# A change to a kernel

A Trainium2 kernel in raw Bass. Each change is traced through the code before it is run; then its result is given, and at the end why.

## The inputs

The reference program's inputs, by name, type and shape:

~~~text
x: float32 [16, 128, 128]
ctx_1024: float32 [16, 128, 128]
L0_attn_Wq: float32 [128, 128]
L0_attn_bq: float32 [128]
L0_attn_Wk: float32 [128, 128]
L0_attn_bk: float32 [128]
L0_attn_Wv: float32 [128, 128]
L0_attn_bv: float32 [128]
L0_attn_Wo: float32 [128, 128]
L0_attn_bo: float32 [128]
L0_attn_rel_k: float32 [41, 8]
L0_attn_rel_v: float32 [41, 8]
L0_xattn_Wq: float32 [128, 128]
L0_xattn_bq: float32 [128]
L0_xattn_Wk: float32 [128, 128]
L0_xattn_bk: float32 [128]
L0_xattn_Wv: float32 [128, 128]
L0_xattn_bv: float32 [128]
L0_xattn_Wo: float32 [128, 128]
L0_xattn_bo: float32 [128]
L0_ffn_router_w: float32 [128, 8]
L0_ffn_router_b: float32 [8]
L0_ffn_sw1: float32 [128, 256]
L0_ffn_sb1: float32 [256]
L0_ffn_sw2: float32 [256, 128]
L0_ffn_sb2: float32 [128]
L0_ffn_rw1: float32 [8, 128, 256]
L0_ffn_rb1: float32 [8, 256]
L0_ffn_rw2: float32 [8, 256, 128]
L0_ffn_rb2: float32 [8, 128]
~~~

## The kernel

This version passes the check below. Parts that the changes do not touch are left out, as marked.

~~~python
import concourse.bass as bass
from concourse import mybir
from contextlib import ExitStack
F32 = mybir.dt.float32
BF16 = mybir.dt.bfloat16
U32 = mybir.dt.uint32
ACT = mybir.ActivationFunctionType
ALU = mybir.AluOpType
AXIS = mybir.AxisListType
P = 128
S = 128
E = 128
H = 16
HD = E // H
MAX_REL = 20
NREL = 2 * MAX_REL + 1
NB = 4
T = NB * S
HB = H * NB
HB_TILE = 8
TILE = HB_TILE * S
NT = HB // HB_TILE
BANK = 512
NQ = 4
QD = P // NQ
HQ = H // NQ
NEXP = 8
TOP_K = 2
HID = 256
NF = HID // P
NPC = 3
WIN = 2 * S - 1
WPAD = 256
EPS = 1e-5
SCALE = float(HD) ** -0.5
MASKED = -1.0e30
Q_PART = [0, 1, 2, 0, 1, 0]
K_PART = [0, 1, 0, 1, 0, 2]
NC = len(Q_PART)
KD = NC * HD
KZ = 65
NSH = 3
KD2 = KZ + NSH
def runs(parts):
    out = []
    for c, p in enumerate(parts):
        if out and out[-1][1] + out[-1][2] == p and out[-1][0] + out[-1][2] == c:
            out[-1][2] += 1
        else:
            out.append([c, p, 1])
    return out
PERIOD = 97.0
DUE = (
# ... lines 54 to 76 left out
F_STEPS = {"xT", "q", "k", "v", "m", "pv", "w2", "pvT", "w2T", "XT", "o", "cT", "ck", "cv", "x1T", "cq", "cm",
           "cpv", "cpvT", "cXT", "co", "x2T", "r", "g", "dn"}
S_STEPS = {"bias", "p1", "p2", "c1", "c2", "up"}
def build(nc, x, ctx, sw, cw, rel_k, rel_v, router_w, router_b, sw1, sb1, sw2, sb2,
          rw1, rb1, rw2, rb2, rel_ext, spread, out):
    NCH = x.shape[0] // NB
# ... lines 83 to 86 left out
    ORDER = [(c, DUE[n][0], DUE[n][1]) for _, c, n in timed]
    F_USES = [s for s in ORDER if s[1] in F_STEPS]
    S_USES = [s for s in ORDER if s[1] in S_STEPS]
    F_USE = {s: n for n, s in enumerate(F_USES)}
    S_USE = {s: n for n, s in enumerate(S_USES)}
    REST_USES = [[s for s in ORDER if s[1] in k] for k in (("q", "cq"), ("k", "ck"))]
    TR_LAST = {"xT": "v", "cT": "cv", "x1T": "cq", "XT": "o", "cXT": "co"}
    TR_USES = [s for s in ORDER if s[1] in TR_LAST]
    OT_USES = [s for s in ORDER if s[1] in ("pv", "cpv")]
    st = ExitStack()
    with st:
        def sb(name, shape, dt=F32):
            return st.enter_context(nc.sbuf_tensor(name, shape, dt))
        def sem(name):
            return st.enter_context(nc.semaphore(name))
        ident = sb("ident", [P, P])
# ... lines 103 to 105 left out
        bcol = sb("bcol", [P, NQ])
        brow = sb("brow", [P, 4, E])
# ... lines 108 to 113 left out
        tri = sb("tri", [P, NEXP, NEXP])
        epst = sb("epst", [P, NB])
        halfm = sb("halfm", [P, NB])
        RK = sb("RK", [KZ, WPAD], BF16)
        RV = sb("RV", [P, QD, NQ, HD])
        xin = [sb(f"xin{i}", [P, NB, E]) for i in range(2)]
        cin = sb("cin", [P, NB, E])
        TR = [sb(f"TR{i}", [P, T]) for i in range(2)]
        x2T = sb("x2T", [P, T])
        part = [sb(f"part{i}", [P, 3, T], BF16) for i in range(3)]
        rest = [sb(f"rest{i}", [P, T]) for i in range(2)]
        QS = [sb(f"QS{i}", [KD2, HB * S], BF16) for i in range(2)]
        KS = [sb(f"KS{i}", [KD2, HB * S], BF16) for i in range(2)]
        VA = [sb(f"VA{i}", [P, NB, H, HD + 1]) for i in range(2)]
        ST = sb("ST", [P, HB * S])
        PC = sb("PC", [P, NPC, TILE])
        MX = [sb(f"MX{i}", [P, HB * NQ]) for i in range(2)]
        NM = [sb(f"NM{i}", [P, 2, QD]) for i in range(2)]
        NR = [sb(f"NR{i}", [P, 2, QD]) for i in range(2)]
        MP = [sb(f"MP{i}", [P, NSH, 2, QD], BF16) for i in range(2)]
        OT = sb("OT", [P, 2 * BANK])
        OW = sb("OW", [P, H * S])
        X = [sb(f"X{i}", [P, NB, H, HD + 1]) for i in range(2)]
        Y = sb("Y", [P, NB, E])
# ... lines 138 to 150 left out
        HT = [sb(f"HT{i}", [P, NF, T]) for i in range(2)]
        wnat = OT[:, 0:8 * P].rearrange("p (w i) -> p w i", w=8)
        relx = OW[0:HD, 0:WPAD]
        relr = OW[0:HD, WPAD:2 * WPAD]
        relp = OW[0:HD, 2 * WPAD:2 * WPAD + 3 * WPAD // 2].bitcast(BF16).rearrange("d (p w) -> d p w", p=3)
        brows = OW[0:NQ, 4 * WPAD:4 * WPAD + E]
        rv_nat = PC[:, 0, :].rearrange("p (a j d) -> p a j d", a=NQ, j=QD)
        cmp_, cmp2 = (Y[:, 2 * i:2 * i + 2, :].rearrange("p b (r e j) -> p (b r) e j", e=NEXP, j=NEXP) for i in range(2))
        rank = sb("rank", [P, NB, NEXP])
        ps_s = [st.enter_context(nc.psum_tensor(f"ps_s{i}", [P, TILE], F32)) for i in range(2)]
        ps_f = [st.enter_context(nc.psum_tensor(f"ps_f{i}", [P, BANK], F32)) for i in range(4)]
        ld_w = sem("ld_w")
        ld_e = sem("ld_e")
        ld_rel = sem("ld_rel")
        ext_done = sem("ext_done")
# ... lines 166 to 168 left out
        ld_x = sem("ld_x")
        ld_c = sem("ld_c")
        c_pool = sem("c_pool")
        c_stk = sem("c_stk")
        c_dve = sem("c_dve")
        rel_step = sem("rel_step")
        wt_ps = sem("wt_ps")
        wt_sb = sem("wt_sb")
        spread_out = sem("spread_out")
        s_full = sem("s_full")
        f_full = sem("f_full")
        T_ready = {k: sem(f"{k}_ready") for k in ("xT", "x1T", "x2T", "cT", "XT", "cXT")}
# ... lines 181 to 183 left out
        low_ready = {k: sem(f"low_{k}") for k in ("q", "k", "ck", "cq")}
# ... lines 185 to 190 left out
        mp_step = [sem(f"mp_step{i}") for i in range(2)]
        shifted = [sem(f"shifted{i}") for i in range(2)]
        sc_ready = sem("sc_ready")
        pr_ready = [sem(f"pr_ready{i}") for i in range(2)]
        ot_ready = [sem(f"ot_ready{i}") for i in range(2)]
        ow_ready = sem("ow_ready")
        xu_ready = [sem(f"xu_ready{i}") for i in range(2)]
# ... lines 198 to 212 left out
        ht_ready = sem("ht_ready")
        dn_done = sem("dn_done")
        stored = sem("stored")
        AB = {"q": 0, "k": 0, "ck": 1, "cq": 1}
        def released(s):
            ch, what, t = s
            return {
# ... lines 220 to 232 left out
                "dn": lambda: (dn_done, (NEXP + 1) * ch + t + 1),
                "bias": lambda: (bias_ready, NT * ch + t + 1), "p1": lambda: (mx_ready[0], NT * ch + t + 1),
                "p2": lambda: (sc_ready, NT * ch + t + 1), "c1": lambda: (mx_ready[1], NT * ch + t + 1),
                "c2": lambda: (pr_ready[1], NT * ch + t + 1), "up": lambda: (ht_ready, (NEXP + 1) * ch + t + 1),
            }[what]()
        R_STEPS = 9
        def take_f(pe, s):
            n = F_USE[s]
            if n >= 4:
                pe.wait_ge(*released(F_USES[n - 4]))
            return ps_f[n % 4]
        def take_s(pe, s):
            n = S_USE[s]
            if n >= 2:
                pe.wait_ge(*released(S_USES[n - 2]))
            return ps_s[n % 2]
        def done_f(e, s):
            e.wait_ge(f_full, F_USE[s] + 1)
            return ps_f[F_USE[s] % 4]
        def transposed(s):
            return TR[TR_USES.index(s) % 2]
        def done_s(e, s):
            e.wait_ge(s_full, S_USE[s] + 1)
            return ps_s[S_USE[s] % 2]
        block = st.enter_context(nc.Block())
        N_W = 8 + 4 + 4
        N_E = 10
        q_runs, k_runs = runs(Q_PART), runs(K_PART)
        N_RUNS = {"q": len(q_runs), "k": len(k_runs), "ck": len(k_runs), "cq": len(q_runs)}
        SLOT = {"q": 0, "k": 1, "ck": 2, "cq": 3}
        @block.sync
        def _(sp):
            def load_x(ch):
                if ch >= 2:
                    sp.wait_ge(y_ready[0], ch - 1)
                sp.dma_start(xin[ch % 2][:, :, :], xv[ch]).then_inc(ld_x, 16)
            def load_c(ch):
                if ch:
                    done_f(sp, (ch - 1, "cT", 0))
                sp.dma_start(cin[:, :, :], cv[ch]).then_inc(ld_c, 16)
            load_x(0)
            for i, (w, _) in enumerate(sw + cw):
                sp.dma_start(wnat[:, i, :], w).then_inc(ld_w, 16)
            for i, b in enumerate([sw[0][1], sw[1][1], cw[0][1], cw[1][1]]):
                sp.dma_start(brows[i:i + 1, :].rearrange("o (d h) -> o d h", h=H), b.rearrange("(o h d) -> o d h", o=1, h=H),
                             allow_slow_non_contiguous=True).then_inc(ld_w, 16)
            for i, b in enumerate([sw[2][1], sw[3][1], cw[2][1], cw[3][1]]):
                sp.dma_start(brow[:, i, :], b.rearrange("(o e) -> o e", o=1).broadcast_to([P, E])).then_inc(ld_w, 16)
            sp.dma_start(relx[:, S - 1 - MAX_REL:S + MAX_REL], rel_k.rearrange("r d -> d r"),
                         allow_slow_non_contiguous=True).then_inc(ld_rel, 16)
            load_c(0)
            sp.wait_ge(rel_step, 4)
            sp.wait_ge(c_stk, 7)
            for c in range(NC):
                sp.dma_start(RK[c * HD:(c + 1) * HD, :], relp[:, K_PART[c], :]).then_inc(ld_rk, 16)
            def load_relative_values():
                n_end = S - 1 - MAX_REL
                sp.dma_start(rel_ext[n_end:S + MAX_REL, :], rel_v).then_inc(ext_done, 16)
                sp.dma_start(rel_ext[0:n_end, :], rel_v[0:1, :].broadcast_to([n_end, HD])).then_inc(ext_done, 16)
                sp.dma_start(rel_ext[S + MAX_REL:WIN, :],
                             rel_v[NREL - 1:NREL, :].broadcast_to([n_end, HD])).then_inc(ext_done, 16)
                sp.wait_ge(ext_done, 48)
                win = bass.AP(rel_ext.tensor, 0, [[HD, P], [HD, S], [1, HD]])
                sp.dma_start(rv_nat.rearrange("p a j d -> p (a j) d"), win).then_inc(ld_rv, 16)
            def load_experts():
                sp.dma_start(rb_row[:, :], router_b.rearrange("(o e) -> o e", o=1).broadcast_to([P, NEXP])).then_inc(ld_e, 16)
                sp.dma_start(hb[:, 0:NEXP, :], rb1.rearrange("e (f p) -> p e f", p=P),
                             allow_slow_non_contiguous=True).then_inc(ld_e, 16)
                sp.dma_start(hb[:, NEXP, :], sb1.rearrange("(f p) -> p f", p=P),
                             allow_slow_non_contiguous=True).then_inc(ld_e, 16)
                sp.dma_start(ob[0:NEXP, :], rb2).then_inc(ld_e, 16)
                sp.dma_start(ob[NEXP:NEXP + 1, :], sb2.rearrange("(o e) -> o e", o=1)).then_inc(ld_e, 16)
                sp.dma_start(w1[:, 0:NEXP, :], rw1.rearrange("e d h -> d e h")).then_inc(ld_e, 16)
                sp.dma_start(w1[:, NEXP, :], sw1).then_inc(ld_e, 16)
                sp.dma_start(w2[:, 0:NEXP, :, :].rearrange("p e f d -> p (e f) d"),
                             rw2.rearrange("e (f p) d -> p (e f) d", p=P)).then_inc(ld_e, 16)
                sp.dma_start(w2[:, NEXP, :, :], sw2.rearrange("(f p) d -> p f d", p=P)).then_inc(ld_e, 16)
                sp.dma_start(wr[:, :], router_w).then_inc(ld_e, 16)
            def stack(ch, what):
                sp.wait_ge(low_ready[what], ch + 1)
                n = 4 * ch + SLOT[what]
                sp.dma_start(spread[n].rearrange("e p t -> p e t"),
                             part[min(SLOT[what], 2)][:, :, :]).then_inc(spread_out, 16)
                stack.count += 1
                sp.wait_ge(spread_out, 16 * stack.count)
                a = AB[what]
                if ch:
                    done_s(sp, (ch - 1, "c2" if a else "p2", NT - 1))
                dst, rr = (QS[a], q_runs) if what in ("q", "cq") else (KS[a], k_runs)
                rows = spread[n].rearrange("e (d h) t -> (e d) (h t)", h=H)
                for c, p, n_ in rr:
                    sp.dma_start(dst[c * HD:(c + n_) * HD, :],
                                 rows[p * HD:(p + n_) * HD, :]).then_inc(stacked[what], 16)
            stack.count = 0
            def shifts(ch, a):
                sp.wait_ge(mp_step[a], 4 * ch + 4)
                for p in range(NSH):
                    for f in range(2):
                        dst = QS[a][KZ + p:KZ + p + 1, f * P * QD:(f + 1) * P * QD]
                        sp.dma_start(dst.rearrange("o (r i) -> o r i", i=QD), MP[a][:, p, f, :]).then_inc(shifted[a], 16)
            for ch, what, t in ORDER:
                if what == "xT" and ch + 1 < NCH:
                    load_x(ch + 1)
                elif what in SLOT:
                    stack(ch, what)
                    if ch == 0 and what == "k":
                        load_relative_values()
                        load_experts()
# ... lines 341 to 349 left out
        def _(g):
            nc.gpsimd.memset(ident[:, :], 0.0).then_inc(c_pool, 1)
            g.wait_ge(c_pool, 1)
            nc.gpsimd.affine_select(out=ident[:, :], in_=ident[:, :], compare_op=ALU.not_equal, fill=1.0,
                                    base=0, pattern=[[-1, P]], channel_multiplier=1).then_inc(c_pool, 1)
            for a in range(2):
                nc.gpsimd.memset(QS[a][0:KD2, :].bitcast(F32), 0.0).then_inc(c_stk, 1)
                nc.gpsimd.memset(KS[a][0:KZ, :].bitcast(F32), 0.0).then_inc(c_stk, 1)
            nc.gpsimd.memset(RK[0:KZ, :], 0.0).then_inc(c_stk, 1)
            g.wait_ge(c_stk, 5)
            for a in range(2):
                nc.gpsimd.memset(KS[a][64:KD2, :], 1.0).then_inc(c_stk, 1)
            g.wait_ge(c_stk, 7)
            nc.gpsimd.memset(maskT[:, :, :], 0.0).then_inc(c_pool, 1)
            nc.gpsimd.memset(tri[:, :, :], 1.0).then_inc(c_pool, 1)
            g.wait_ge(c_pool, 4)
            nc.gpsimd.affine_select(out=maskT[:, :, :], in_=maskT[:, :, :], compare_op=ALU.is_ge, fill=MASKED,
                                    base=0, pattern=[[0, 1], [1, S]], channel_multiplier=-1).then_inc(c_pool, 1)
            nc.gpsimd.affine_select(out=tri[:, :, :], in_=tri[:, :, :], compare_op=ALU.is_gt, fill=0.0,
                                    base=0, pattern=[[1, NEXP], [-1, NEXP]], channel_multiplier=0).then_inc(c_pool, 1)
            nc.gpsimd.tensor_copy(identb[:, :], ident[:, :]).then_inc(c_pool, 1)
            nc.gpsimd.memset(epst[:, :], EPS).then_inc(c_pool, 1)
            nc.gpsimd.memset(halfm[:, :], -0.5).then_inc(c_pool, 1)
            g.wait_ge(c_pool, 9)
            g.wait_ge(ld_w, 16 * N_W)
            for ch, what, t in ORDER:
                if what in SLOT:
                    i, r = min(SLOT[what], 2), rest[int(what in ("k", "ck"))]
                    g.wait_ge(rest_ready[what], ch + 1)
                    nc.gpsimd.tensor_copy(part[i][:, 1, :], r[:, :]).then_inc(mid_ready[what], 1)
                    g.wait_ge(mid_ready[what], ch + 1)
                    nc.gpsimd.tensor_tensor(part[i][:, 2, :], r[:, :], part[i][:, 1, :],
                                            ALU.subtract).then_inc(low_ready[what], 1)
                elif what in ("xT", "x1T"):
                    a = int(what == "x1T")
                    r = x1 if a else xin[ch % 2]
                    done_f(g, (ch, what, 0))
                    nc.gpsimd.tensor_tensor(r[:, :, :], r[:, :, :],
                                            brow[:, 2 * a + 1:2 * a + 2, :].broadcast_to([P, NB, E]),
                                            ALU.add).then_inc(res_ready[a], 1)
                elif what == "m" and ch == 0:
                    g.wait_ge(ld_rv, 16)
                    nc.gpsimd.tensor_copy(RV[:, :, :, :], rv_nat.rearrange("p a j d -> p j a d")).then_inc(rv_ready, 1)
                elif what in ("o", "co", "fln"):
                    k = ["o", "co", "fln"].index(what)
                    g.wait_ge(mv_ready[k], ch + 1)
                    nc.gpsimd.tensor_tensor(ve[k][:, :], mv[k][:, :, 1], epst[:, :], ALU.add).then_inc(ve_ready[k], 1)
                    g.wait_ge(ve_ready[k], ch + 1)
                    nc.gpsimd.tensor_tensor(rstd[k][:, :], ve[k][:, :], halfm[:, :], ALU.pow).then_inc(rstd_ready[k], 1)
        @block.tensor
        def _(pe):
            pe.wait_ge(c_pool, 9)
            pe.wait_ge(ld_w, 16 * N_W)
            for i in range(8):
                nc.tensor.transpose(ps_s[i // 4][:, (i % 4) * P:(i % 4 + 1) * P], wnat[:, i, :],
                                    ident[:, :]).then_inc(wt_ps, 1)
            nc.tensor.transpose(ps_f[3][:, 0:NQ], brows, ident[0:NQ, 0:NQ]).then_inc(wt_ps, 1)
            pe.wait_ge(wt_sb, 5)
            pe.wait_ge(c_dve, 5)
            pe.wait_ge(c_stk, 7)
            def transposes(s, src):
                ps = take_f(pe, s)
                for b in range(NB):
                    last = nc.tensor.transpose(ps[:, b * S:(b + 1) * S], src(b), ident[:, :])
                last.then_inc(f_full, 1)
            def project(s, w, src):
                ps = take_f(pe, s)
                nc.tensor.matmul(ps[:, :], wT[:, w, :], src[:, :], start=True, stop=True).then_inc(f_full, 1)
            def rows(s, w, src):
                ps = take_f(pe, s)
                for b in range(NB):
                    last = nc.tensor.matmul(ps[:, b * E:(b + 1) * E], src[:, b * S:(b + 1) * S], wT[:, w, :],
                                            start=True, stop=True)
                last.then_inc(f_full, 1)
            def scores(s, a, kd, masked):
                ps, t = take_s(pe, s), s[2]
                for half in range(2):
                    if masked:
                        nc.tensor.matmul(ps[:, half * BANK:(half + 1) * BANK], identb[:, :],
                                         maskT[:, :, :].broadcast_to([P, 4, S]), start=True, stop=False,
                                         skip_group_check=True)
                    for j in range(4):
                        c = (t * HB_TILE + half * 4 + j) * S
                        o = (half * 4 + j) * S
                        last = nc.tensor.matmul(ps[:, o:o + S], KS[a][0:kd, c:c + S], QS[a][0:kd, c:c + S],
                                                start=not masked and j == 0, stop=j == 3, skip_group_check=True)
                last.then_inc(s_full, 1)
            def maxima(s, a):
                pe.wait_ge(mx_ready[a], NT * (s[0] + 1))
                ps = take_f(pe, s)
                for f in range(2):
                    last = nc.tensor.transpose(ps[:, f * P:(f + 1) * P], MX[a][:, f * P:(f + 1) * P], ident[:, :])
                last.then_inc(f_full, 1)
            def values(s, a, prob_of):
                ps = take_f(pe, s)
                for j in range(HQ):
                    for b in range(NB):
                        h = HQ * s[2] + j
                        last = nc.tensor.matmul(ps[b * QD:b * QD + HD + 1, j * S:(j + 1) * S], VA[a][:, b, h, :],
                                                prob_of(h, b), start=j == 0, stop=j == HQ - 1,
                                                tile_position=(0, b * QD), skip_group_check=True)
                last.then_inc(f_full, 1)
            def to_tokens(s, src):
                ps = take_f(pe, s)
                for j in range(HQ):
                    last = nc.tensor.transpose(ps[:, j * P:(j + 1) * P], src(HQ * s[2] + j), ident[:, :])
                last.then_inc(f_full, 1)
# ... lines 457 to 460 left out
            for s in ORDER:
# ... lines 462 to 498 left out
                    last.then_inc(s_full, 1)
                elif what == "p1":
                    if t == 0:
                        pe.wait_ge(stacked["k"], 16 * N_RUNS["k"] * (ch + 1))
                    scores(s, 0, KZ, False)
                elif what in ("m", "cm"):
                    maxima(s, int(what == "cm"))
                elif what == "p2":
                    if t == 0:
                        pe.wait_ge(shifted[0], 16 * 2 * NSH * (ch + 1))
                    scores(s, 0, KD2, False)
                elif what == "c1":
                    if t == 0:
                        pe.wait_ge(stacked["ck"], 16 * N_RUNS["ck"] * (ch + 1))
                        pe.wait_ge(stacked["cq"], 16 * N_RUNS["cq"] * (ch + 1))
                    scores(s, 1, KZ, True)
                elif what == "c2":
                    if t == 0:
                        pe.wait_ge(shifted[1], 16 * 2 * NSH * (ch + 1))
                    scores(s, 1, KD2, True)
                elif what in ("pv", "cpv"):
                    a = int(what == "cpv")
                    pe.wait_ge(va_ready[a], ch + 1)
                    pe.wait_ge(pr_ready[a], NT * ch + 2 * t + 2)
                    values(s, a, (lambda h, b: pc_h[:, (NT * ch + h // 2) % NPC, h % 2, b, :]) if a else (lambda h, b: st_h[:, h, b, :]))
                elif what == "w2":
                    pe.wait_ge(pr_ready[0], NT * (ch + 1))
                    if t == 0:
                        pe.wait_ge(rv_ready, 1)
# ... lines 528 to 536 left out
                    last.then_inc(f_full, 1)
                elif what in ("pvT", "cpvT"):
                    pe.wait_ge(ot_ready[int(what == "cpvT")], NQ * ch + t + 1)
                    to_tokens(s, lambda h: OT[:, h % (2 * HQ) * S:(h % (2 * HQ) + 1) * S])
                elif what == "w2T":
                    pe.wait_ge(ow_ready, NQ * (ch + 1))
                    to_tokens(s, lambda h: OW[:, h * S:(h + 1) * S])
# ... lines 544 to 586 left out
                    last.then_inc(f_full, 1)
        @block.scalar
        def _(act):
            for i in range(2):
                act.wait_ge(wt_ps, 4 * (i + 1))
                src = ps_s[i][:, 0:BANK].rearrange("p (w o) -> p w o", w=4)
                nc.scalar.copy(wT[:, 4 * i:4 * i + 2, :].rearrange("p w (d h) -> p w d h", h=H),
                               src[:, 0:2, :].rearrange("p w (h d) -> p w d h", h=H)).then_inc(wt_sb, 1)
                nc.scalar.copy(wT[:, 4 * i + 2:4 * i + 4, :], src[:, 2:4, :]).then_inc(wt_sb, 1)
            act.wait_ge(wt_ps, 9)
            nc.scalar.copy(bcol[:, :], ps_f[3][:, 0:NQ]).then_inc(wt_sb, 1)
            act.wait_ge(wt_sb, 5)
            for s in ORDER:
                ch, what, t = s
                if what in ("xT", "x1T", "x2T", "cT", "XT", "cXT"):
# ... lines 602 to 605 left out
                    if what != "x2T" and TR_USES.index(s) >= 2:
                        c_, w_, _ = TR_USES[TR_USES.index(s) - 2]
                        done_f(act, (c_, TR_LAST[w_], 0))
                    nc.scalar.copy(dst[:, :], ps[:, :]).then_inc(T_ready[what], 1)
                elif what in SLOT:
                    ps = done_f(act, s)
# ... lines 612 to 626 left out
                elif what == "p2":
                    act.wait_ge(sc_ready, NT * ch + t + 1)
                    w = ST[:, t * TILE:(t + 1) * TILE]
                    nc.scalar.activation(w, w, ACT.Exp, scale=SCALE).then_inc(pr_ready[0], 1)
                elif what == "c2":
                    ps = done_s(act, s)
                    n = NT * ch + t
                    if n == 0:
                        act.wait_ge(rv_ready, 1)
                    if n >= NPC:
                        c_, t_ = divmod(n - NPC, NT)
                        done_f(act, (c_, "cpv", t_ // 2))
                    nc.scalar.activation(PC[:, n % NPC, :], ps[:, :], ACT.Exp, scale=SCALE).then_inc(pr_ready[1], 1)
                elif what in ("pv", "cpv"):
                    ps = done_f(act, s)
                    n = OT_USES.index(s)
                    if n >= 2:
                        c_, w_, t_ = OT_USES[n - 2]
                        done_f(act, (c_, w_ + "T", t_))
                    nc.scalar.copy(OT[:, t % 2 * BANK:(t % 2 + 1) * BANK], ps[:, :]).then_inc(ot_ready[int(what == "cpv")], 1)
                elif what == "w2":
                    ps = done_f(act, s)
                    if ch:
# ... lines 650 to 664 left out
                elif what == "up":
# ... lines 666 to 671 left out
                    for f in range(NF):
                        last = nc.scalar.activation(HT[n % 2][:, f, :], ps[:, f * T:(f + 1) * T], ACT.Gelu,
                                                    bias=hb[:, e, f:f + 1])
                    last.then_inc(ht_ready, 1)
        @block.vector
        def _(v):
            for a in range(2):
                nc.vector.memset(VA[a][:, :, :, HD:HD + 1], 1.0).then_inc(c_dve, 1)
            nc.vector.memset(gw[:, :, :], 0.0).then_inc(c_dve, 1)
            v.wait_ge(c_dve, 3)
            nc.vector.memset(gw[:, :, NEXP:NEXP + 1], 1.0).then_inc(c_dve, 1)
            for i in range(4):
                if i == 3:
                    v.wait_ge(wt_sb, 5)
                last = nc.vector.memset(ps_f[i][:, :], 0.0)
            last.then_inc(c_dve, 1)
            v.wait_ge(ld_rel, 16)
            n_end = S - 1 - MAX_REL
            nc.vector.tensor_copy(relx[:, 0:n_end], relx[:, n_end:n_end + 1].broadcast_to([HD, n_end]))
            nc.vector.tensor_copy(relx[:, S + MAX_REL:WPAD],
                                  relx[:, S + MAX_REL - 1:S + MAX_REL].broadcast_to([HD, WPAD - S - MAX_REL])).then_inc(c_dve, 1)
            v.wait_ge(c_dve, 6)
            nc.vector.tensor_copy(relp[:, 0, :], relx).then_inc(rel_step, 1)
            v.wait_ge(rel_step, 1)
            nc.vector.tensor_tensor(relr, relx, relp[:, 0, :], ALU.subtract).then_inc(rel_step, 1)
            v.wait_ge(rel_step, 2)
            nc.vector.tensor_copy(relp[:, 1, :], relr).then_inc(rel_step, 1)
            v.wait_ge(rel_step, 3)
            nc.vector.tensor_tensor(relp[:, 2, :], relr, relp[:, 1, :], ALU.subtract).then_inc(rel_step, 1)
            v.wait_ge(ld_w, 16 * N_W)
            v.wait_ge(wt_sb, 5)
            def flat(a):
                return a[:, :, :].rearrange("p b e -> p (b e)")
            def statistics(k, ch, y):
                for b in range(NB):
                    last = nc.vector.bn_stats(stats[k][:, b, :], y[:, b, :])
                last.then_inc(st_ready[k], 1)
                v.wait_ge(st_ready[k], ch + 1)
                for b in range(NB):
                    last = nc.vector.bn_aggr(mv[k][:, b, :], stats[k][:, b, :])
                last.then_inc(mv_ready[k], 1)
            def normalise(k, ch, y, o):
                v.wait_ge(rstd_ready[k], ch + 1)
                for b in range(NB):
                    last = nc.vector.tensor_scalar(o[:, b, :], y[:, b, :], mv[k][:, b, 0:1], rstd[k][:, b:b + 1],
                                                   ALU.subtract, ALU.mult)
                last.then_inc(ln_ready[k], 1)
            for s in ORDER:
                ch, what, t = s
                if what in SLOT:
                    ps = done_f(v, s)
                    i = min(SLOT[what], 2)
                    v.wait_ge(hi_ready[what], ch + 1)
                    k = int(what in ("k", "ck"))
                    n = REST_USES[k].index(s)
                    if n:
                        v.wait_ge(low_ready[REST_USES[k][n - 1][1]], REST_USES[k][n - 1][0] + 1)
                    b = ["q", "k", "cq", "ck"].index(what)
                    nc.vector.scalar_tensor_tensor(rest[k][:, :], ps[:, :], bcol[:, b:b + 1], part[i][:, 0, :],
                                                   ALU.add, ALU.subtract).then_inc(rest_ready[what], 1)
                elif what in ("v", "cv"):
                    a = int(what == "cv")
# ... lines 734 to 749 left out
                elif what == "c1":
                    ps = done_s(v, s)
                    nc.vector.tensor_reduce(MX[1][:, t * 32:(t + 1) * 32], ps[:, :].rearrange("p (c i) -> p c i", i=QD),
                                            AXIS.X, ALU.max, apply_transpose=True).then_inc(mx_ready[1], 1)
                elif what in ("m", "cm"):
                    a = int(what == "cm")
                    ps = done_f(v, s)
                    nc.vector.tensor_reduce(NM[a][:, :, :], ps[:, 0:2 * P].rearrange("p (f a i) -> p f i a", f=2, a=NQ),
                                            AXIS.X, ALU.max, negate=True).then_inc(negmax[a], 1)
                    v.wait_ge(negmax[a], ch + 1)
                    if ch:
                        v.wait_ge(shifted[a], 16 * 2 * NSH * ch)
                    nc.vector.tensor_copy(MP[a][:, 0, :, :], NM[a][:, :, :]).then_inc(mp_step[a], 1)
                    v.wait_ge(mp_step[a], 4 * ch + 1)
                    nc.vector.tensor_tensor(NR[a][:, :, :], NM[a][:, :, :], MP[a][:, 0, :, :], ALU.subtract).then_inc(mp_step[a], 1)
                    v.wait_ge(mp_step[a], 4 * ch + 2)
                    nc.vector.tensor_copy(MP[a][:, 1, :, :], NR[a][:, :, :]).then_inc(mp_step[a], 1)
                    v.wait_ge(mp_step[a], 4 * ch + 3)
                    nc.vector.tensor_tensor(MP[a][:, 2, :, :], NR[a][:, :, :], MP[a][:, 1, :, :], ALU.subtract).then_inc(mp_step[a], 1)
                elif what == "p2":
                    ps = done_s(v, s)
# ... lines 771 to 813 left out
                    def over(a):
                        return a[:, :].rearrange("p (b o) -> p b o", o=1).broadcast_to([P, NB, NEXP])
# ... lines 816 to 857 left out
_ATTN = ["Wq", "bq", "Wk", "bk", "Wv", "bv", "Wo", "bo"]
_INS = (["x", "ctx_1024"] + [f"L0_attn_{n}" for n in _ATTN] + ["L0_attn_rel_k", "L0_attn_rel_v"]
        + [f"L0_xattn_{n}" for n in _ATTN]
        + [f"L0_ffn_{n}" for n in ["router_w", "router_b", "sw1", "sb1", "sw2", "sb2", "rw1", "rb1", "rw2", "rb2"]])
def kernel(**inputs):
# ... lines 863 to 867 left out
    for name in _INS:
        a = np.ascontiguousarray(inputs[name])
        arrays[f"in_{name}"] = a
        ap[name] = nc.dram_tensor(f"in_{name}", a.shape, mybir.dt.from_np(a.dtype), kind="ExternalInput").ap()
    shape = inputs["x"].shape
    out = nc.dram_tensor("out_x", shape, mybir.dt.float32, kind="ExternalOutput").ap()
    rel_ext = nc.dram_tensor("rel_v_by_distance", (WIN, HD), mybir.dt.float32, kind="Internal").ap()
    spread = nc.dram_tensor("parts_by_head", (4 * (shape[0] // NB), 3, E, T), mybir.dt.bfloat16, kind="Internal").ap()
    def layer(p):
        return [(ap[f"{p}_W{n}"], ap[f"{p}_b{n}"]) for n in "qkvo"]
# ... lines 878 to 884 left out
~~~

## The check

Each version is built for the chip and then run in the instruction-level simulator with its race detector on. The run must end, and the outputs must be finite and agree with the reference within bounds. A version can fail by a data race, a semaphore race, a deadlock, NaN or inf, wrong values, a read of memory that it has not written, or a refusal by the build. The simulator fills memory that was never written with NaN and refuses most reads of bytes that still belong to an earlier tile. The race detector takes semaphore waits and drains, with what follows from them, as order. Queue order serves between TensorE's matmuls and transposes, except in the row-tile case below; on another engine it does not order a compute instruction's write after an earlier compute instruction's read, whatever the distance. It also counts as data races, when nothing orders them, two engines on one PSUM bank and 32-partition quadrant, reads included; two matmuls from different row tiles of one tiling mode into one bank and quadrant; and two Pool instructions in which different Q7 cores both read or both write the same 16 partitions, the cores being counted from each operand's start partition. A wait on an engine's compute instruction covers its earlier compute instructions. Most reads of SBUF or PSUM bytes last written under another tensor's name are refused, padding included.

## Change 1, to the kernel above

~~~diff
--- before.py
+++ after.py
@@ -159,7 +159,9 @@
         rank = sb("rank", [P, NB, NEXP])
         ps_s = [st.enter_context(nc.psum_tensor(f"ps_s{i}", [P, TILE], F32)) for i in range(2)]
         ps_f = [st.enter_context(nc.psum_tensor(f"ps_f{i}", [P, BANK], F32)) for i in range(4)]
-        ld_w = sem("ld_w")
+        ld_w = [sem(f"ld_w{i}") for i in range(2)]
+        ld_b = sem("ld_b")
+        ld_br = sem("ld_br")
         ld_e = sem("ld_e")
         ld_rel = sem("ld_rel")
         ext_done = sem("ext_done")
@@ -169,12 +171,14 @@
         ld_x = sem("ld_x")
         ld_c = sem("ld_c")
         c_pool = sem("c_pool")
-        c_stk = sem("c_stk")
+        zeroed = [sem(f"zeroed{i}") for i in range(2)]
+        ones = sem("ones")
+        rk_zero = sem("rk_zero")
         c_dve = sem("c_dve")
         rel_step = sem("rel_step")
         wt_ps = sem("wt_ps")
         wt_sb = sem("wt_sb")
-        spread_out = sem("spread_out")
+        spread_out = {k: sem(f"spread_out_{k}") for k in ("q", "k", "ck", "cq")}
         s_full = sem("s_full")
         f_full = sem("f_full")
         T_ready = {k: sem(f"{k}_ready") for k in ("xT", "x1T", "x2T", "cT", "XT", "cXT")}
@@ -191,6 +195,7 @@
         mp_step = [sem(f"mp_step{i}") for i in range(2)]
         shifted = [sem(f"shifted{i}") for i in range(2)]
         sc_ready = sem("sc_ready")
+        ex_ready = sem("ex_ready")
         pr_ready = [sem(f"pr_ready{i}") for i in range(2)]
         ot_ready = [sem(f"ot_ready{i}") for i in range(2)]
         ow_ready = sem("ow_ready")
@@ -233,7 +238,7 @@
                 "dn": lambda: (dn_done, (NEXP + 1) * ch + t + 1),
                 "bias": lambda: (bias_ready, NT * ch + t + 1), "p1": lambda: (mx_ready[0], NT * ch + t + 1),
                 "p2": lambda: (sc_ready, NT * ch + t + 1), "c1": lambda: (mx_ready[1], NT * ch + t + 1),
-                "c2": lambda: (pr_ready[1], NT * ch + t + 1), "up": lambda: (ht_ready, (NEXP + 1) * ch + t + 1),
+                "c2": lambda: (ex_ready, NT * ch + t + 1), "up": lambda: (ht_ready, (NEXP + 1) * ch + t + 1),
             }[what]()
         R_STEPS = 9
         def take_f(pe, s):
@@ -251,11 +256,12 @@
             return ps_f[F_USE[s] % 4]
         def transposed(s):
             return TR[TR_USES.index(s) % 2]
+        def ot_slot(s):
+            return OT_USES.index(s) % 2 * BANK
         def done_s(e, s):
             e.wait_ge(s_full, S_USE[s] + 1)
             return ps_s[S_USE[s] % 2]
         block = st.enter_context(nc.Block())
-        N_W = 8 + 4 + 4
         N_E = 10
         q_runs, k_runs = runs(Q_PART), runs(K_PART)
         N_RUNS = {"q": len(q_runs), "k": len(k_runs), "ck": len(k_runs), "cq": len(q_runs)}
@@ -271,18 +277,15 @@
                     done_f(sp, (ch - 1, "cT", 0))
                 sp.dma_start(cin[:, :, :], cv[ch]).then_inc(ld_c, 16)
             load_x(0)
-            for i, (w, _) in enumerate(sw + cw):
-                sp.dma_start(wnat[:, i, :], w).then_inc(ld_w, 16)
-            for i, b in enumerate([sw[0][1], sw[1][1], cw[0][1], cw[1][1]]):
-                sp.dma_start(brows[i:i + 1, :].rearrange("o (d h) -> o d h", h=H), b.rearrange("(o h d) -> o d h", o=1, h=H),
-                             allow_slow_non_contiguous=True).then_inc(ld_w, 16)
-            for i, b in enumerate([sw[2][1], sw[3][1], cw[2][1], cw[3][1]]):
-                sp.dma_start(brow[:, i, :], b.rearrange("(o e) -> o e", o=1).broadcast_to([P, E])).then_inc(ld_w, 16)
+            for i, (w, _) in enumerate(sw):
+                sp.dma_start(wnat[:, i, :], w).then_inc(ld_w[0], 16)
             sp.dma_start(relx[:, S - 1 - MAX_REL:S + MAX_REL], rel_k.rearrange("r d -> d r"),
                          allow_slow_non_contiguous=True).then_inc(ld_rel, 16)
+            for i, (w, _) in enumerate(cw):
+                sp.dma_start(wnat[:, 4 + i, :], w).then_inc(ld_w[1], 16)
             load_c(0)
-            sp.wait_ge(rel_step, 4)
-            sp.wait_ge(c_stk, 7)
+            sp.wait_ge(rel_step, 5)
+            sp.wait_ge(rk_zero, 1)
             for c in range(NC):
                 sp.dma_start(RK[c * HD:(c + 1) * HD, :], relp[:, K_PART[c], :]).then_inc(ld_rk, 16)
             def load_relative_values():
@@ -308,33 +311,36 @@
                              rw2.rearrange("e (f p) d -> p (e f) d", p=P)).then_inc(ld_e, 16)
                 sp.dma_start(w2[:, NEXP, :, :], sw2.rearrange("(f p) d -> p f d", p=P)).then_inc(ld_e, 16)
                 sp.dma_start(wr[:, :], router_w).then_inc(ld_e, 16)
+            def spread_parts(ch, what):
+                sp.wait_ge(low_ready[what], ch + 1)
+                sp.dma_start(spread[4 * ch + SLOT[what]].rearrange("e p t -> p e t"),
+                             part[min(SLOT[what], 2)][:, :, :]).then_inc(spread_out[what], 16)
             def stack(ch, what):
-                sp.wait_ge(low_ready[what], ch + 1)
-                n = 4 * ch + SLOT[what]
-                sp.dma_start(spread[n].rearrange("e p t -> p e t"),
-                             part[min(SLOT[what], 2)][:, :, :]).then_inc(spread_out, 16)
-                stack.count += 1
-                sp.wait_ge(spread_out, 16 * stack.count)
                 a = AB[what]
+                if ch == 0:
+                    sp.wait_ge(zeroed[a], 2)
+                sp.wait_ge(spread_out[what], 16 * (ch + 1))
                 if ch:
                     done_s(sp, (ch - 1, "c2" if a else "p2", NT - 1))
                 dst, rr = (QS[a], q_runs) if what in ("q", "cq") else (KS[a], k_runs)
-                rows = spread[n].rearrange("e (d h) t -> (e d) (h t)", h=H)
+                rows = spread[4 * ch + SLOT[what]].rearrange("e (d h) t -> (e d) (h t)", h=H)
                 for c, p, n_ in rr:
                     sp.dma_start(dst[c * HD:(c + n_) * HD, :],
                                  rows[p * HD:(p + n_) * HD, :]).then_inc(stacked[what], 16)
-            stack.count = 0
             def shifts(ch, a):
                 sp.wait_ge(mp_step[a], 4 * ch + 4)
                 for p in range(NSH):
-                    for f in range(2):
-                        dst = QS[a][KZ + p:KZ + p + 1, f * P * QD:(f + 1) * P * QD]
-                        sp.dma_start(dst.rearrange("o (r i) -> o r i", i=QD), MP[a][:, p, f, :]).then_inc(shifted[a], 16)
+                    dst = QS[a][KZ + p:KZ + p + 1, :].rearrange("o (r c) -> o r c", r=P)
+                    sp.dma_start(dst, MP[a][:, p, :, :].rearrange("r f i -> r (f i)")).then_inc(shifted[a], 16)
             for ch, what, t in ORDER:
                 if what == "xT" and ch + 1 < NCH:
                     load_x(ch + 1)
                 elif what in SLOT:
-                    stack(ch, what)
+                    spread_parts(ch, what)
+                    if what == "k":
+                        stack(ch, "q")
+                    if what != "q":
+                        stack(ch, what)
                     if ch == 0 and what == "k":
                         load_relative_values()
                         load_experts()
@@ -352,26 +358,19 @@
             g.wait_ge(c_pool, 1)
             nc.gpsimd.affine_select(out=ident[:, :], in_=ident[:, :], compare_op=ALU.not_equal, fill=1.0,
                                     base=0, pattern=[[-1, P]], channel_multiplier=1).then_inc(c_pool, 1)
-            for a in range(2):
-                nc.gpsimd.memset(QS[a][0:KD2, :].bitcast(F32), 0.0).then_inc(c_stk, 1)
-                nc.gpsimd.memset(KS[a][0:KZ, :].bitcast(F32), 0.0).then_inc(c_stk, 1)
-            nc.gpsimd.memset(RK[0:KZ, :], 0.0).then_inc(c_stk, 1)
-            g.wait_ge(c_stk, 5)
-            for a in range(2):
-                nc.gpsimd.memset(KS[a][64:KD2, :], 1.0).then_inc(c_stk, 1)
-            g.wait_ge(c_stk, 7)
+            nc.gpsimd.memset(RK[0:KZ, :], 0.0).then_inc(rk_zero, 1)
+            nc.gpsimd.memset(tri[:, :, :], 1.0).then_inc(c_pool, 1)
+            nc.gpsimd.memset(epst[:, :], EPS).then_inc(c_pool, 1)
+            nc.gpsimd.memset(halfm[:, :], -0.5).then_inc(c_pool, 1)
             nc.gpsimd.memset(maskT[:, :, :], 0.0).then_inc(c_pool, 1)
-            nc.gpsimd.memset(tri[:, :, :], 1.0).then_inc(c_pool, 1)
-            g.wait_ge(c_pool, 4)
+            g.wait_ge(c_pool, 6)
             nc.gpsimd.affine_select(out=maskT[:, :, :], in_=maskT[:, :, :], compare_op=ALU.is_ge, fill=MASKED,
                                     base=0, pattern=[[0, 1], [1, S]], channel_multiplier=-1).then_inc(c_pool, 1)
             nc.gpsimd.affine_select(out=tri[:, :, :], in_=tri[:, :, :], compare_op=ALU.is_gt, fill=0.0,
                                     base=0, pattern=[[1, NEXP], [-1, NEXP]], channel_multiplier=0).then_inc(c_pool, 1)
             nc.gpsimd.tensor_copy(identb[:, :], ident[:, :]).then_inc(c_pool, 1)
-            nc.gpsimd.memset(epst[:, :], EPS).then_inc(c_pool, 1)
-            nc.gpsimd.memset(halfm[:, :], -0.5).then_inc(c_pool, 1)
             g.wait_ge(c_pool, 9)
-            g.wait_ge(ld_w, 16 * N_W)
+            g.wait_ge(ld_br, 16 * 4)
             for ch, what, t in ORDER:
                 if what in SLOT:
                     i, r = min(SLOT[what], 2), rest[int(what in ("k", "ck"))]
@@ -387,9 +386,18 @@
                     nc.gpsimd.tensor_tensor(r[:, :, :], r[:, :, :],
                                             brow[:, 2 * a + 1:2 * a + 2, :].broadcast_to([P, NB, E]),
                                             ALU.add).then_inc(res_ready[a], 1)
-                elif what == "m" and ch == 0:
+                elif what == "bias" and ch == 0 and t == 0:
                     g.wait_ge(ld_rv, 16)
                     nc.gpsimd.tensor_copy(RV[:, :, :, :], rv_nat.rearrange("p a j d -> p j a d")).then_inc(rv_ready, 1)
+                elif what == "p1" and ch == 0 and t == 0:
+                    nc.gpsimd.memset(QS[1][0:KD2, :].bitcast(F32), 0.0).then_inc(zeroed[1], 1)
+                    nc.gpsimd.memset(KS[1][0:KZ, :].bitcast(F32), 0.0).then_inc(zeroed[1], 1)
+                elif what == "c2":
+                    n = NT * ch + t
+                    g.wait_ge(ex_ready, n + 1)
+                    w = PC[:, n % NPC, :].rearrange("p (g q) -> p g q", q=S)
+                    nc.gpsimd.affine_select(out=w, in_=w, compare_op=ALU.is_ge, fill=0.0, base=0,
+                                            pattern=[[0, HB_TILE], [1, S]], channel_multiplier=-1).then_inc(pr_ready[1], 1)
                 elif what in ("o", "co", "fln"):
                     k = ["o", "co", "fln"].index(what)
                     g.wait_ge(mv_ready[k], ch + 1)
@@ -398,15 +406,18 @@
                     nc.gpsimd.tensor_tensor(rstd[k][:, :], ve[k][:, :], halfm[:, :], ALU.pow).then_inc(rstd_ready[k], 1)
         @block.tensor
         def _(pe):
-            pe.wait_ge(c_pool, 9)
-            pe.wait_ge(ld_w, 16 * N_W)
+            pe.wait_ge(c_pool, 2)
             for i in range(8):
+                if i % 4 == 0:
+                    pe.wait_ge(ld_w[i // 4], 16 * 4)
                 nc.tensor.transpose(ps_s[i // 4][:, (i % 4) * P:(i % 4 + 1) * P], wnat[:, i, :],
                                     ident[:, :]).then_inc(wt_ps, 1)
-            nc.tensor.transpose(ps_f[3][:, 0:NQ], brows, ident[0:NQ, 0:NQ]).then_inc(wt_ps, 1)
+                if i == 3:
+                    pe.wait_ge(ld_b, 16 * 4)
+                    nc.tensor.transpose(ps_f[3][:, 0:NQ], brows, ident[0:NQ, 0:NQ]).then_inc(wt_ps, 1)
             pe.wait_ge(wt_sb, 5)
             pe.wait_ge(c_dve, 5)
-            pe.wait_ge(c_stk, 7)
+            pe.wait_ge(c_pool, 9)
             def transposes(s, src):
                 ps = take_f(pe, s)
                 for b in range(NB):
@@ -438,7 +449,8 @@
                 pe.wait_ge(mx_ready[a], NT * (s[0] + 1))
                 ps = take_f(pe, s)
                 for f in range(2):
-                    last = nc.tensor.transpose(ps[:, f * P:(f + 1) * P], MX[a][:, f * P:(f + 1) * P], ident[:, :])
+                    last = nc.tensor.transpose(ps[:, f * P:(f + 1) * P],
+                                               MX[a][:, :].rearrange("p (r f) -> p f r", f=2)[:, f, :], ident[:, :])
                 last.then_inc(f_full, 1)
             def values(s, a, prob_of):
                 ps = take_f(pe, s)
@@ -499,23 +511,26 @@
                     last.then_inc(s_full, 1)
                 elif what == "p1":
                     if t == 0:
+                        pe.wait_ge(ones, 1)
                         pe.wait_ge(stacked["k"], 16 * N_RUNS["k"] * (ch + 1))
                     scores(s, 0, KZ, False)
                 elif what in ("m", "cm"):
                     maxima(s, int(what == "cm"))
                 elif what == "p2":
                     if t == 0:
-                        pe.wait_ge(shifted[0], 16 * 2 * NSH * (ch + 1))
+                        pe.wait_ge(ones, 1)
+                        pe.wait_ge(shifted[0], 16 * NSH * (ch + 1))
                     scores(s, 0, KD2, False)
                 elif what == "c1":
                     if t == 0:
+                        pe.wait_ge(ones, 2)
                         pe.wait_ge(stacked["ck"], 16 * N_RUNS["ck"] * (ch + 1))
                         pe.wait_ge(stacked["cq"], 16 * N_RUNS["cq"] * (ch + 1))
                     scores(s, 1, KZ, True)
                 elif what == "c2":
                     if t == 0:
-                        pe.wait_ge(shifted[1], 16 * 2 * NSH * (ch + 1))
-                    scores(s, 1, KD2, True)
+                        pe.wait_ge(shifted[1], 16 * NSH * (ch + 1))
+                    scores(s, 1, KD2, False)
                 elif what in ("pv", "cpv"):
                     a = int(what == "cpv")
                     pe.wait_ge(va_ready[a], ch + 1)
@@ -537,7 +552,8 @@
                     last.then_inc(f_full, 1)
                 elif what in ("pvT", "cpvT"):
                     pe.wait_ge(ot_ready[int(what == "cpvT")], NQ * ch + t + 1)
-                    to_tokens(s, lambda h: OT[:, h % (2 * HQ) * S:(h % (2 * HQ) + 1) * S])
+                    o = ot_slot((ch, what[:-1], t))
+                    to_tokens(s, lambda h: OT[:, o + h % HQ * S:o + (h % HQ + 1) * S])
                 elif what == "w2T":
                     pe.wait_ge(ow_ready, NQ * (ch + 1))
                     to_tokens(s, lambda h: OW[:, h * S:(h + 1) * S])
@@ -587,14 +603,20 @@
                     last.then_inc(f_full, 1)
         @block.scalar
         def _(act):
+            for i, b in enumerate([sw[0][1], sw[1][1], cw[0][1], cw[1][1]]):
+                nc.scalar.dma_start(brows[i:i + 1, :].rearrange("o (d h) -> o d h", h=H),
+                                    b.rearrange("(o h d) -> o d h", o=1, h=H), allow_slow_non_contiguous=True).then_inc(ld_b, 16)
+            for i, b in enumerate([sw[2][1], sw[3][1], cw[2][1], cw[3][1]]):
+                nc.scalar.dma_start(brow[:, i, :], b.rearrange("(o e) -> o e", o=1).broadcast_to([P, E])).then_inc(ld_br, 16)
             for i in range(2):
-                act.wait_ge(wt_ps, 4 * (i + 1))
+                act.wait_ge(wt_ps, 5 * i + 4)
                 src = ps_s[i][:, 0:BANK].rearrange("p (w o) -> p w o", w=4)
                 nc.scalar.copy(wT[:, 4 * i:4 * i + 2, :].rearrange("p w (d h) -> p w d h", h=H),
                                src[:, 0:2, :].rearrange("p w (h d) -> p w d h", h=H)).then_inc(wt_sb, 1)
                 nc.scalar.copy(wT[:, 4 * i + 2:4 * i + 4, :], src[:, 2:4, :]).then_inc(wt_sb, 1)
-            act.wait_ge(wt_ps, 9)
-            nc.scalar.copy(bcol[:, :], ps_f[3][:, 0:NQ]).then_inc(wt_sb, 1)
+                if i == 0:
+                    act.wait_ge(wt_ps, 5)
+                    nc.scalar.copy(bcol[:, :], ps_f[3][:, 0:NQ]).then_inc(wt_sb, 1)
             act.wait_ge(wt_sb, 5)
             for s in ORDER:
                 ch, what, t = s
@@ -636,14 +658,15 @@
                     if n >= NPC:
                         c_, t_ = divmod(n - NPC, NT)
                         done_f(act, (c_, "cpv", t_ // 2))
-                    nc.scalar.activation(PC[:, n % NPC, :], ps[:, :], ACT.Exp, scale=SCALE).then_inc(pr_ready[1], 1)
+                    nc.scalar.activation(PC[:, n % NPC, :], ps[:, :], ACT.Exp, scale=SCALE).then_inc(ex_ready, 1)
                 elif what in ("pv", "cpv"):
                     ps = done_f(act, s)
                     n = OT_USES.index(s)
                     if n >= 2:
                         c_, w_, t_ = OT_USES[n - 2]
                         done_f(act, (c_, w_ + "T", t_))
-                    nc.scalar.copy(OT[:, t % 2 * BANK:(t % 2 + 1) * BANK], ps[:, :]).then_inc(ot_ready[int(what == "cpv")], 1)
+                    o = ot_slot(s)
+                    nc.scalar.copy(OT[:, o:o + BANK], ps[:, :]).then_inc(ot_ready[int(what == "cpv")], 1)
                 elif what == "w2":
                     ps = done_f(act, s)
                     if ch:
@@ -675,6 +698,23 @@
                     last.then_inc(ht_ready, 1)
         @block.vector
         def _(v):
+            def one_rows(a):
+                v.wait_ge(zeroed[a], a + 1)
+                nc.vector.memset(KS[a][64:KD2, :], 1.0).then_inc(ones, 1)
+            nc.vector.memset(KS[0][0:KZ, :].bitcast(F32), 0.0).then_inc(zeroed[0], 1)
+            v.wait_ge(ld_rel, 16)
+            n_end = S - 1 - MAX_REL
+            nc.vector.tensor_copy(relx[:, 0:n_end], relx[:, n_end:n_end + 1].broadcast_to([HD, n_end]))
+            nc.vector.tensor_copy(relx[:, S + MAX_REL:WPAD],
+                                  relx[:, S + MAX_REL - 1:S + MAX_REL].broadcast_to([HD, WPAD - S - MAX_REL])).then_inc(rel_step, 1)
+            v.wait_ge(rel_step, 1)
+            nc.vector.tensor_copy(relp[:, 0, :], relx).then_inc(rel_step, 1)
+            v.wait_ge(rel_step, 2)
+            nc.vector.tensor_tensor(relr, relx, relp[:, 0, :], ALU.subtract).then_inc(rel_step, 1)
+            v.wait_ge(rel_step, 3)
+            nc.vector.tensor_copy(relp[:, 1, :], relr).then_inc(rel_step, 1)
+            v.wait_ge(rel_step, 4)
+            nc.vector.tensor_tensor(relp[:, 2, :], relr, relp[:, 1, :], ALU.subtract).then_inc(rel_step, 1)
             for a in range(2):
                 nc.vector.memset(VA[a][:, :, :, HD:HD + 1], 1.0).then_inc(c_dve, 1)
             nc.vector.memset(gw[:, :, :], 0.0).then_inc(c_dve, 1)
@@ -682,24 +722,12 @@
             nc.vector.memset(gw[:, :, NEXP:NEXP + 1], 1.0).then_inc(c_dve, 1)
             for i in range(4):
                 if i == 3:
-                    v.wait_ge(wt_sb, 5)
+                    v.wait_ge(wt_sb, 3)
                 last = nc.vector.memset(ps_f[i][:, :], 0.0)
             last.then_inc(c_dve, 1)
-            v.wait_ge(ld_rel, 16)
-            n_end = S - 1 - MAX_REL
-            nc.vector.tensor_copy(relx[:, 0:n_end], relx[:, n_end:n_end + 1].broadcast_to([HD, n_end]))
-            nc.vector.tensor_copy(relx[:, S + MAX_REL:WPAD],
-                                  relx[:, S + MAX_REL - 1:S + MAX_REL].broadcast_to([HD, WPAD - S - MAX_REL])).then_inc(c_dve, 1)
-            v.wait_ge(c_dve, 6)
-            nc.vector.tensor_copy(relp[:, 0, :], relx).then_inc(rel_step, 1)
-            v.wait_ge(rel_step, 1)
-            nc.vector.tensor_tensor(relr, relx, relp[:, 0, :], ALU.subtract).then_inc(rel_step, 1)
-            v.wait_ge(rel_step, 2)
-            nc.vector.tensor_copy(relp[:, 1, :], relr).then_inc(rel_step, 1)
-            v.wait_ge(rel_step, 3)
-            nc.vector.tensor_tensor(relp[:, 2, :], relr, relp[:, 1, :], ALU.subtract).then_inc(rel_step, 1)
-            v.wait_ge(ld_w, 16 * N_W)
-            v.wait_ge(wt_sb, 5)
+            nc.vector.memset(QS[0][0:KD2, :].bitcast(F32), 0.0).then_inc(zeroed[0], 1)
+            one_rows(0)
+            v.wait_ge(ld_br, 16 * 4)
             def flat(a):
                 return a[:, :, :].rearrange("p b e -> p (b e)")
             def statistics(k, ch, y):
@@ -719,6 +747,8 @@
             for s in ORDER:
                 ch, what, t = s
                 if what in SLOT:
+                    if ch == 0 and what == "ck":
+                        one_rows(1)
                     ps = done_f(v, s)
                     i = min(SLOT[what], 2)
                     v.wait_ge(hi_ready[what], ch + 1)
@@ -758,7 +788,7 @@
                                             AXIS.X, ALU.max, negate=True).then_inc(negmax[a], 1)
                     v.wait_ge(negmax[a], ch + 1)
                     if ch:
-                        v.wait_ge(shifted[a], 16 * 2 * NSH * ch)
+                        v.wait_ge(shifted[a], 16 * NSH * ch)
                     nc.vector.tensor_copy(MP[a][:, 0, :, :], NM[a][:, :, :]).then_inc(mp_step[a], 1)
                     v.wait_ge(mp_step[a], 4 * ch + 1)
                     nc.vector.tensor_tensor(NR[a][:, :, :], NM[a][:, :, :], MP[a][:, 0, :, :], ALU.subtract).then_inc(mp_step[a], 1)
~~~

### Trace

1. The diff, hunk by hunk.
 - Semaphores: `ld_w` is split in two, and `ld_b` and `ld_br` are added. `c_stk` becomes `zeroed[0..1]`, `ones`, `rk_zero`. `spread_out` becomes a dict, and `ex_ready` is new.
 - `released("c2")` now names `ex_ready`, and `ot_slot` picks the OT half.
 - SP: fewer loads, `rel_step` 5, `spread_parts` apart from `stack`, q stacked at k, one shift DMA per part.
 - Pool: set-up reordered, RV copied at `bias`, QS[1]/KS[1] zeroed at `p1`, a select on PC at `c2`.
 - PE: split load waits, brows transposed fifth, strided `maxima`, `ones` waits, c2 unmasked.
 - ACT: bias DMAs, wt_ps thresholds, `ex_ready`, OT slot.
 - Vector: zeroing, the relp chain first, `one_rows`, `wt_sb` 3, smaller `shifted` counts.

2. Weight loads. `ld_w[0]` gets 4 × 16 = 64 and `ld_w[1]` gets 64; PE waits 64 on each before i=0 and i=4. `ld_b` and `ld_br` reach 64 each from ACT's queue, and every wait asks the full total. `brows` is OW rows 0-3, columns 1024-1151; `relp` ends at column 512+384=896, so there is no overlap. Pool and vector both wait `ld_br` 64 before any use of `brow`.

3. Set-up transposes. wt_ps runs 1-4 for i=0..3, 5 for brows, 6-9 for i=4..7. ACT waits 4, then 5, then 9. wt_sb: 1, 2 are wT, 3 is bcol, 4, 5 are wT. Does vector wipe ps_f[3] too early? It waits `wt_sb` 3, and the third increment is the bcol copy, so PE's write and ACT's read are over. Vector's later read of bcol is covered by the same wait. PE enters its loop after wt_sb 5 and c_dve 5 (VA 2, gw 1, gw 1, PSUM 1 = 5).

4. Pool constants. c_pool: ident memset 1, select 2, tri 3, epst 4, halfm 5, maskT 6; wait 6; then 7, 8, 9. PE's wait at 2 is met by the ident select, since the increments come from one engine and a wait covers earlier instructions. Mask and identb are covered by PE's later wait at 9. RK is zeroed before `rk_zero` 1, which SP waits before writing rows 0-47.

5. Relative keys. The two edge copies give rel_step 1, relp0 2, relr 3, relp1 4, relp2 5. Each reader waits the preceding number (1, 2, 3, 4), and SP waits 5. `relx` comes from `ld_rel` 16. No old c_dve 6 is needed in the printed lines.

6. Zero rows for a=0. Vector memsets KS[0][0:65], giving `zeroed[0]` 1, and later QS[0][0:68], giving 2. `one_rows(0)` waits 1 and writes KS rows 64-67, so the overlap on row 64 is ordered. SP's stack waits 2 before writing rows 0-47 (KD=6·8=48). PE waits `ones` 1 in p1, which also covers the QS memset before it. Bias reads QS[0] earlier; its lines are left out, but a wait on stacked q would imply zeroed[0] 2.

7. Zero rows for a=1. Pool writes QS[1] and KS[1] at the first p1, `zeroed[1]` 1, 2. Vector at ck waits a+1=2, then writes rows 64-67, giving `ones` 2. SP waits 2 before ck or cq is stacked, and c1 waits ones 2 and both stacks. Could this be a cycle? If ck stood before p1 in ORDER, vector would stop at ck, Pool would stop at its own ck for `rest_ready`, and p1 would not be reached. The DUE table is left out, so this order cannot be fixed; nothing printed puts ck before p1.

8. Delayed q stack. SP at q issues only the spread; at k it waits low_ready[k], spreads k, then stacks q, then k. If bias stood before k in ORDER, PE might wait for stacked q too early. That too rests on the omitted table; printed p1 waits for stacked k only and bias comes before it, so the position of bias relative to k is open. Each spread semaphore reaches 16(ch+1) before its DRAM rows are read back, and `rows` uses the same index 4ch+SLOT. Reuse of `part` is guarded in omitted ACT lines.

9. Maxima layout. MX column m covers score columns 32m..32m+31, m in 0..255. The new view takes m=2r+f: f=0 takes 0, 2, …, 254; f=1 takes 1, 3, …, 255. NM[r,f,i] is therefore the maximum for column 32(2r+f)+i = 64r+32f+i. The new DMA splits the 8192-column row by r=128 into 64 columns and writes 64r+(32f+i). Check r=0,f=1,i=0: column 32, m=1. Check r=127,f=1,i=31: 8128+63=8191, m=255. The layouts agree. MP's last two dims are contiguous, so `(f i)` merges. The destination sits on one partition, so the DMA page's partition-step warning is not touched.

10. Shift counts. NSH=3 DMAs per chunk give 48; PE waits 48(ch+1), vector waits 48·ch before MP is rewritten. At ch=0 SP waits mp_step 4, at ch=1 it waits 8. The previous chunk's p2/c2 readers of QS are passed in `stack` by `done_s` of tile NT-1.

11. Mask moved after Exp. c1 is still masked, so the maxima are causal. c2 omits the mask, so `start` is true at j=0 of each bank; per the PSUM page later matmuls find clear bits and overwrite disjoint columns, so values are right. The select keeps q−k ≥ 0, with base, multiplier and query step equal to maskT's; TILE is 8 groups × 128. Could a future key overflow Exp? It would need a scaled excess above 88, and ordinary score sizes stay far below. The operand is SBUF, so Pool may access it.

12. PC ordering. ACT exp n gives ex_ready n+1; Pool waits it, selects in place, gives pr_ready[1] n+1; PE's cpv t waits 8ch+2t+2, its two tiles 2t and 2t+1. For n=3, ACT waits cpv 0, which waited pr_ready 2 and so Pool's select of slot 0. For n=8 (ch 1, t 0), tile 5 of chunk 0, cpv 2, pr_ready 6: slot 8%3=2=5%3. Closed. PSUM release by ex_ready is correct, for only ACT reads it. At n=0 `rv_ready` protects rv_nat in slot 0; Pool's copy now sits at bias after ld_rv 16, issued by SP at k.

13. OT slots. The half is n%2 by OT_USES. The n-th writer waits for the transposes of use n-2, the same half. The reader takes `(ch, what[:-1], t)`, so pvT→pv and cpvT→cpv, and h%HQ = j. The writer writes all 512 columns. This holds under any interleaving, and wnat in OT is done with by wt_ps 9.

14. Weighing. No printed line gives a race, a wrong count or a wrong layout. The riskiest new access is Pool's in-place write of PC between Exp and cpv, closed by `g.wait_ge(ex_ready, n + 1)` with the select's `pr_ready[1]`. What remains is a deadlock if the omitted order has ck before p1 or bias before k; no printed line shows it. The forecast is a pass.

Verdict before the run: it passes the check (chance of passing: 82 in 100).

### Result

The version passed the check.

## Why change 1 passed

A near version failed with a data race:

~~~text
RaceCondition: Serialization hazard (Pool instruction with Q7 core 4 writing SBUF partitions 64-79 then Pool instruction with Q7 core 0 writing SBUF partitions 64-79): the earlier instruction is Pool instruction #20 and engine Pool is only synchronized with Pool instructions through #19 when the current instruction issues; two Q7 cores both reading, or both writing, the same 16 SBUF partitions at the same time can corrupt data and hang the Pool engine (seen on trn2 hardware). Make the Pool engine wait for the earlier instruction's completion before it issues the current one.
Earlier instruction:
[cut]
~~~

From that version to this one:

~~~diff
--- before.py
+++ after.py
@@ -372,8 +372,4 @@
             g.wait_ge(c_pool, 9)
             g.wait_ge(ld_br, 16 * 4)
-            def one_rows(a):
-                g.wait_ge(zeroed[a], 2)
-                nc.gpsimd.memset(KS[a][64:KD2, :], 1.0).then_inc(ones, 1)
-                g.wait_ge(ones, a + 1)
             for ch, what, t in ORDER:
                 if what in SLOT:
@@ -392,5 +388,4 @@
                                             ALU.add).then_inc(res_ready[a], 1)
                 elif what == "bias" and ch == 0 and t == 0:
-                    one_rows(0)
                     g.wait_ge(ld_rv, 16)
                     nc.gpsimd.tensor_copy(RV[:, :, :, :], rv_nat.rearrange("p a j d -> p j a d")).then_inc(rv_ready, 1)
@@ -398,5 +393,4 @@
                     nc.gpsimd.memset(QS[1][0:KD2, :].bitcast(F32), 0.0).then_inc(zeroed[1], 1)
                     nc.gpsimd.memset(KS[1][0:KZ, :].bitcast(F32), 0.0).then_inc(zeroed[1], 1)
-                    one_rows(1)
                 elif what == "c2":
                     n = NT * ch + t
@@ -705,4 +699,7 @@
         @block.vector
         def _(v):
+            def one_rows(a):
+                v.wait_ge(zeroed[a], a + 1)
+                nc.vector.memset(KS[a][64:KD2, :], 1.0).then_inc(ones, 1)
             nc.vector.memset(KS[0][0:KZ, :].bitcast(F32), 0.0).then_inc(zeroed[0], 1)
             v.wait_ge(ld_rel, 16)
@@ -730,4 +727,5 @@
             last.then_inc(c_dve, 1)
             nc.vector.memset(QS[0][0:KD2, :].bitcast(F32), 0.0).then_inc(zeroed[0], 1)
+            one_rows(0)
             v.wait_ge(ld_br, 16 * 4)
             def flat(a):
@@ -750,4 +748,6 @@
                 ch, what, t = s
                 if what in SLOT:
+                    if ch == 0 and what == "ck":
+                        one_rows(1)
                     ps = done_f(v, s)
                     i = min(SLOT[what], 2)
~~~

The place most easily broken is the write of rows 64 to 67 of `KS[0]`. The rule comes from the message: two Q7 cores may not both write the same 16 partitions unless a Pool wait for the earlier instruction's completion, or an explicit drain, stands between the instructions. Cores are counted from the operand's start, so a Pool `memset(KS[a][64:KD2, :], 1.0)` puts core 0 on partitions 64-79, which core 4 serves in an operand starting at 0.

The near version issued that memset from Pool, in `one_rows(0)` at `bias`, behind only `g.wait_ge(zeroed[a], 2)`. For a=0 both increments come from Vector, which had by then waited for none of Pool's work in the loop, so the wait does not cover that work. The message's cores 4 and 0 fit this. Likely its #20 is the subtraction ending in `low_ready[what]`: `mid_ready` orders the copy before it, and no later wait before the memset covers the subtraction. The cut message does not name the pair, and `DUE` is left out.

The passing version issues it from Vector, after `v.wait_ge(zeroed[a], a + 1)`, which orders it behind the zeroing of row 64. Every Pool compute operand in the printed lines now starts at partition 0. Before change 1 the memset also stood on Pool, protected by `g.wait_ge(c_stk, 5)` before it and `g.wait_ge(c_stk, 7)` after it.

The trace in hindsight. The forecast was right. Step 6 came nearest: it ordered Vector's writes of rows 0-64 and 64-67 through `zeroed[0]`, and PE behind them through `ones`. It never counted Q7 cores from an operand's start, and step 14 names the PC select as the riskiest access, so the risk that the near version shows was not examined. Steps 12 and 13 recount correctly: n=8 gives tile 5, cpv 2, pr_ready 6, slot 2. Steps 6, 7 and 8 rested partly on left-out lines: the bias reads, the order of ck and p1, and that of bias and k. The pass shows that neither feared deadlock occurs in the real order. On a chip this version was not run.

To carry over. When a memset of a partition slice that does not start at 0 is moved on or between Pool instructions, count the Q7 cores from the operand's start and look for a Pool wait on the neighbouring Pool instructions; a wait on another engine's increments may not cover them.
